# A change to a kernel

A Trainium2 kernel in raw Bass. Each change is traced through the code before it is run; then its result is given, and at the end why.

## The inputs

From the reference program:

~~~python
kernel_name = 'mk_vit_tower_d1_tok_img768_r4_1c338b'
~~~

The reference program's inputs, by name, type and shape:

~~~text
x: float32 [32, 3, 96, 96]
L0_tok_ln1_w: float32 [768]
L0_tok_ln1_b: float32 [768]
L0_tok_W: float32 [768, 192]
L0_tok_b: float32 [192]
L0_tok_ln2_w: float32 [192]
L0_tok_ln2_b: float32 [192]
L0_tok_cls: float32 [1, 192]
L0_tok_pos: float32 [37, 192]
L0_attn_A_re: float32 [192, 64]
L0_attn_A_im: float32 [192, 64]
L0_attn_B_mat: float32 [192, 64]
L0_attn_C_mat: float32 [192, 64]
L0_attn_delta: float32 [192]
L0_ffn_gate_weight: float32 [16, 192]
L0_ffn_Wg: float32 [16, 768, 192]
L0_ffn_Wu: float32 [16, 768, 192]
L0_ffn_Wd: float32 [16, 192, 768]
L0_ffn_Ws_g: float32 [384, 192]
L0_ffn_Ws_u: float32 [384, 192]
L0_ffn_Ws_d: float32 [192, 384]
~~~

## The kernel

This version passes the check below. Parts that the changes do not touch are left out, as marked.

~~~python
from contextlib import ExitStack
import numpy as np
import concourse.bass as bass
from concourse import mybir
F32 = mybir.dt.float32
F32R = mybir.dt.float32r
BF16 = mybir.dt.bfloat16
I32 = mybir.dt.int32
U32 = mybir.dt.uint32
ALU = mybir.AluOpType
ACT = mybir.ActivationFunctionType
P = 128
B, CH, IMG, PATCH = 32, 3, 96, 16
GRID = IMG // PATCH
SP = GRID * GRID
L = SP + 1
D = 192
D2 = D - P
PD = PATCH * PATCH * CH
KC = PD // P
M = B * SP
MT = M // P
N = B * L
NT = -(-N // P)
NLAST = N - (NT - 1) * P
NS = 64
E = 16
CAP = -(-N * 2 // E)
HC = CAP // 2
FE = 4 * D
FT = FE // P
FS = FE // 2
FST = FS // P
EPS = 1e-5
HB = B // 2
HM = HB * SP
LOW, HIGH = 6, 7
EXPS = list(range(LOW)) + [LOW * a for a in range(HIGH)]
SLOT_M = EXPS + [LOW * a for a in range(HIGH)] + [1, 1]
NSLOT = len(SLOT_M)
S_HI, S_SW, S_RE, S_IM = LOW, LOW + HIGH, NSLOT - 2, NSLOT - 1
REP = P // E
BITS = 3
ROUNDS = 10
MAGIC = 1.5 * 2.0 ** 23
TWO_PI = 6.2831850
WG, WU, WK, WD = 0, FE, 2 * FE, 3 * FE
WLEN = 3 * FE + FT * D
SG, SU, SK, SD = 0, FS, 2 * FS, 3 * FS
SLEN = 3 * FS + FST * D
C_ID = 0
C_IOTA = C_ID + P
C_OFF = C_IOTA + CAP
C_SIG = C_OFF + NSLOT
C_BO = C_SIG + 1
C_SCL = C_BO + P
C_TOK = C_SCL + ROUNDS
C_TRI = C_TOK + 4 * NT
C_MAG = C_TRI + P
C_LEN = C_MAG + 1
POOL_FROM = 24
PE_LAGS = 2
IDX_GROUPS = [(0, 2), (2, 4), (4, 6), (6, 8), (8, E)]
UNITS = 18
UNITS_BEFORE = [min(2 * i + 1, UNITS) for i in range(ROUNDS + 1)]
NCOL = 7
def constants():
    f = np.zeros((P, C_LEN), np.float32)
    p = np.arange(P)
    f[:, C_ID:C_ID + P] = np.eye(P)
    f[:, C_IOTA:C_IOTA + CAP] = 1 + np.arange(CAP)
    low = p < NS
    for s in range(NSLOT):
        real = low if s < S_SW else (~low if s < S_RE else np.full(P, s == S_RE))
        f[:, C_OFF + s] = np.where(real, 0.25, 0.0)
    f[:, C_SIG] = np.where(low, 1.0, -1.0)
    f[:, C_BO:C_BO + P] = (p[:, None] % E) == (p[None, :] % E)
    for i in range(ROUNDS):
        f[:, C_SCL + i] = 2.0 ** (BITS * (ROUNDS - 1 - i))
    for t in range(NT):
        n = np.minimum(t * P + p, N - 1)
        b, l = n // L, n % L
        m = np.where(l > 0, b * SP + l - 1, M)
        f[:, C_TOK + 4 * t:C_TOK + 4 * t + 4] = np.stack([n // P, n % P, m // P, m % P], 1)
    f[:, C_TRI:C_TRI + P] = p[:, None] < p[None, :]
    f[:, C_MAG] = MAGIC
    i = np.zeros((P, ROUNDS + MT), np.int32)
    for r in range(ROUNDS):
        i[:, r] = (p // E) << (BITS * (ROUNDS - 1 - r))
    m = np.arange(MT)[None, :] * P + p[:, None]
    i[:, ROUNDS:] = m + m // SP + 1
    return f, i
class Steps:
    def __init__(self, eng, sem):
        self.eng, self.sem, self.n = eng, sem, 0
    def __call__(self, ins):
        ins.then_inc(self.sem, 1)
        self.n += 1
    def settle(self):
        self.eng.wait_ge(self.sem, self.n)
def vit_kernel(nc, xT, xtok, W, lnw, bias_rows, cls, pos0, posm, ssmT, gwT, Wexp, Wsh, cf, ci, out):
    ctx = ExitStack()
    with ctx:
        def sb(name, shape, dt=F32):
            return ctx.enter_context(nc.sbuf_tensor(name, shape, dt))
        def sem(name):
            return ctx.enter_context(nc.semaphore(name))
        x3d = nc.dram_tensor("x3d", [M + 1, D], F32).ap()
        cst = sb("cst", [P, C_LEN])
        csti = sb("csti", [P, ROUNDS + MT], I32)
        ident = cst[:, C_ID:C_ID + P]
        RA = sb("RA", [P, 11840])
        xT_sb = RA[:, 0:KC * M].rearrange("p (c m) -> p c m", c=KC)
# ... lines 114 to 127 left out
        WW = big[:, 0:KC * 2 * D].rearrange("p (c k d) -> p c k d", c=KC, k=2)
# ... lines 129 to 140 left out
        Kt = sb("Kt", [P, 2, LOW * HIGH])
        crow = sb("crow", [1, 2, D])
        clsk = sb("clsk", [P, SP])
# ... lines 144 to 154 left out
        gws = sb("gws", [P, 2, E])
        gw8 = sb("gw8", [P, 2, REP, E])
        S = sb("S", [P, B, L])
        junk = sb("junk", [P, N], BF16)
        bo = sb("bo", [P, P], BF16)
        T = sb("T", [P, 1], I32)
# ... lines 161 to 168 left out
        trib = sb("trib", [P, P], BF16)
        idb = sb("idb", [P, P], BF16)
# ... lines 171 to 173 left out
        R = sb("R", [P, NT, E, NCOL], BF16)
# ... lines 175 to 186 left out
        with ExitStack() as first:
            RB = first.enter_context(nc.sbuf_tensor("RB", [P, 2 * NSLOT * D], F32))
        VA = RB[:, 0:NSLOT * D].rearrange("p (s d) -> p s d", s=NSLOT)
        VB = RB[:, NSLOT * D:2 * NSLOT * D].rearrange("p (s d) -> p s d", s=NSLOT)
# ... lines 191 to 198 left out
        bank = [ctx.enter_context(nc.psum_tensor(f"bank{i}", [P, 512], F32)) for i in range(8)]
        ld_c, ld_w, ld_r, ld_ssm, ld_pos, ld_g, ld_sh = (
            sem(f"ld_{n}") for n in ("c", "w", "r", "ssm", "pos", "g", "sh"))
        ld_xT = [sem(f"ld_xT{i}") for i in range(3)]
        ld_xk = [sem(f"ld_xk{i}") for i in range(3)]
        ld_gu = [sem(f"ld_gu{i}") for i in range(2)]
        ld_wd = [sem(f"ld_wd{i}") for i in range(2)]
        v_own, p_own = sem("v_own"), sem("p_own")
        names = """pool_const ww wwsum wc dim_done theta_done E_done frac_done sin_done zpow co_done H1_done H2_done
            HV_done bp_done k7 k7sb kT ktsb stats1 rs1 z_done z_used cls_h n2_done h_aff mv2_done rs2 mv3_done rs3 u_done u_done2
            uT uT_out uT_out2 diag_done lag_done yp_done y1pe ycls_done y_done yT yT_used mv4_done rs4 x3_done x3_done2 x3T_ps x3T_out
            x3_st sc_ps sc_out cand_s cnt_s cond_s J_s add_s T_s st_ps st_out R_done tb_ps eq_done a_ps seq_done
            sel_done c_ps pos_done oh_done idx_ps idx_done shg_ps shs_done shu_done shh_done shd_ps base_done base_st cls_st
            xg_T xgT_done hhi_done hlo_done dhi_done dlo_done gu_done silu_done h_done o_done ob_done scat""".split()
        s = {n: sem(n) for n in names}
        gath = [sem("gath0"), sem("gath1")]
        block = ctx.enter_context(nc.Block())
        TG = 3
        NG = MT // TG
        chunks = [(0, 384), (384, 384), (768, 385)]
        batches = [(0, 14), (14, 14), (28, 4)]
        ORDER = [MT] + list(range(MT))
        LAGS = [(0, j) for j in range(PE_LAGS)] + [(1, j) for j in range(POOL_FROM)]
        pieces1, pieces2 = [(0, 11), (11, 11), (22, 10)], [(0, 8), (8, 8)]
        Y1_BANK = [2, 3, 7]
        TB0 = NT * E
        Zb = lambda t: bank[[0, 1, 2, 3, 7, 4, 5, 6, 0][t]][:, 0:D]
        Jb = bank[6][:, 0:1]
        NPOOL = SP - POOL_FROM
        def yp(k, buffer=0):
            a = (buffer * (B + HB) + k * B) * NPOOL
            n = HB if k else B
            return RA[:, a:a + n * NPOOL].rearrange("p (b s) -> p b s", s=NPOOL)
        @block.sync
        def _(sp):
            sp.dma_start(ssm[:, :, :], ssmT).then_inc(ld_ssm, 16)
            sp.dma_start(vec[:, :, :], lnw).then_inc(ld_w, 16)
            sp.dma_start(Wr[:, :, :], W.rearrange("(c p) d -> p c d", p=P)).then_inc(ld_w, 16)
            for i in range(NG):
                c = slice(i * TG * P, (i + 1) * TG * P)
                sp.dma_start(xtok_sb[:, i * TG:(i + 1) * TG, :],
                             xtok[c, :].rearrange("(t p) c -> p t c", p=P)).then_inc(ld_xk[i], 16)
                sp.dma_start(xT_sb[:, :, c], xT[:, :, c]).then_inc(ld_xT[i], 16)
            sp.dma_start(bp[:, :, :], posm).then_inc(ld_pos, 16)
            sp.dma_start(wsh[:, :], Wsh).then_inc(ld_sh, 16)
            sp.wait_ge(s["stats1"], MT)
            for e in range(2):
                sp.dma_start(ring[:, e, 0:WD], Wexp[e, :, 0:WD]).then_inc(ld_gu[e], 16)
                sp.dma_start(ring[:, e, WD:WLEN], Wexp[e, :, WD:WLEN]).then_inc(ld_wd[e], 16)
            for i, t in enumerate(ORDER):
                if i <= TG:
                    sp.wait_ge(s["x3_done"], i + 1)
                else:
                    sp.wait_ge(s["x3_done2"], i - TG)
                pp = 1 if t == MT else P
                sp.dma_start(x3d[t * P:t * P + pp, :], u[0:pp, t, :]).then_inc(s["x3_st"], 16)
            sp.wait_ge(s["base_done"], MT + 1)
            sp.dma_start(out[:, 0:1, :].rearrange("b o d -> o b d"),
                         base_cls[:, :].unsqueeze(1).to_broadcast([1, B, D])).then_inc(s["cls_st"], 16)
            with sp.Fori(0, E // 2 - 1) as i:
                for k in range(2):
# ... lines 260 to 266 left out
        def _(pool):
            g_ = nc.gpsimd
            own = Steps(pool, p_own)
            own(g_.memset(ones[:, :], 1.0))
            own(g_.memset(oneb[:, :], 1.0))
            own(g_.memset(half[:, :], -0.5))
            own(g_.memset(T[:, :], 0))
            g_.memset(stok[:, NT - 1, :], -1.0).then_inc(s["pool_const"], 1)
            def inv_std(k, mv, a, b, pp, ready, count, done):
                pool.wait_ge(s[ready], count)
                own(g_.tensor_scalar(rs[0:pp, k, a:b], mv[0:pp, a:b, 1], EPS, None, ALU.add))
                own(g_.tensor_scalar(nm[0:pp, k, a:b], mv[0:pp, a:b, 0], -1.0, None, ALU.mult))
                own.settle()
                own(g_.tensor_tensor(rs[0:pp, k, a:b], rs[0:pp, k, a:b], half[0:pp, a:b], ALU.pow))
                own.settle()
                g_.tensor_tensor(nm[0:pp, k, a:b], nm[0:pp, k, a:b], rs[0:pp, k, a:b],
                                 ALU.mult).then_inc(s[done], 1)
            pool.wait_ge(ld_ssm, 16)
            Are, Aim, Bm, Cm, dl = (ssm[:, i, :] for i in range(5))
            zr, zi = VA[:, S_RE, :], VA[:, S_IM, :]
# ... lines 287 to 289 left out
            own(g_.tensor_tensor(c(5), Bm, Cm, ALU.mult))
            own.settle()
            g_.tensor_tensor(c(3), c(3), c(4), ALU.add).then_inc(s["co_done"], 1)
            pool.wait_ge(ld_c, 32)
            inv_std(0, mv1, 0, TG, P, "stats1", TG, "rs1")
            inv_std(2, mv3, MT, MT + 1, 1, "mv3_done", 1, "rs3")
            inv_std(0, mv1, TG, 2 * TG, P, "stats1", 2 * TG, "rs1")
            pool.wait_ge(ld_pos, 16)
            pool.wait_ge(ld_r, 16)
            g_.tensor_tensor(bp[:, :, :], bp[:, :, :], rows[:, 2, :].unsqueeze(1).to_broadcast([P, MT, D]),
                             ALU.add).then_inc(s["bp_done"], 1)
            inv_std(1, mv2, 0, TG, P, "mv2_done", TG, "rs2")
            pool.wait_ge(s["zpow"], 1)
            own(g_.tensor_tensor(c(2), zr, ones[:, 0:1].to_broadcast([P, D]), ALU.subtract))
            own(g_.tensor_tensor(c(6), zi, Aim, ALU.mult))
            own(g_.tensor_tensor(c(7), zi, Are, ALU.mult))
            own.settle()
            own(g_.tensor_tensor(c(8), c(2), Are, ALU.mult))
            own(g_.tensor_tensor(c(9), c(2), Aim, ALU.mult))
            own.settle()
            own(g_.tensor_tensor(c(8), c(8), c(6), ALU.add))
            g_.tensor_tensor(c(9), c(9), c(7), ALU.subtract).then_inc(s["co_done"], 1)
            inv_std(0, mv1, 2 * TG, 3 * TG, P, "stats1", 3 * TG, "rs1")
            def affine(g):
                a, b = g * TG, (g + 1) * TG
                pool.wait_ge(s["n2_done"], b)
                pool.wait_ge(s["bp_done"], 1)
                own(g_.tensor_tensor(h[:, a:b, :], h[:, a:b, :],
                                     rows[:, 1, :].unsqueeze(1).to_broadcast([P, TG, D]), ALU.mult))
                own.settle()
                g_.tensor_tensor(h[:, a:b, :], h[:, a:b, :], bp[:, a:b, :], ALU.add).then_inc(s["h_aff"], 1)
            def group_std(k, mv, g, ready, extra, done):
                inv_std(k, mv, g * TG, (g + 1) * TG, P, ready, (g + 1) * TG + extra, done)
            affine(0)
            group_std(1, mv2, 1, "mv2_done", 0, "rs2")
            group_std(1, mv2, 2, "mv2_done", 0, "rs2")
            group_std(2, mv3, 0, "mv3_done", 1, "rs3")
            group_std(2, mv3, 1, "mv3_done", 1, "rs3")
            group_std(2, mv3, 2, "mv3_done", 1, "rs3")
            own(g_.tensor_copy(bo[:, :], cst[:, C_BO:C_BO + P]))
            own(g_.tensor_copy(trib[:, :], cst[:, C_TRI:C_TRI + P]))
            own(g_.tensor_copy(idb[:, :], ident))
            own(g_.tensor_copy(
                R[:, :, :, 0:4], cst[:, C_TOK:C_TOK + 4 * NT].rearrange("p (t k) -> p t k", k=4)
                .unsqueeze(2).to_broadcast([P, NT, E, 4])))
            pool.wait_ge(ld_g, 64)
            own(g_.tensor_copy(gw8[:, 0, :, :], gws[:, 0, :].unsqueeze(1).to_broadcast([P, REP, E])))
            g_.tensor_copy(gw8[0:D2, 1, :, :], gws[0:D2, 1, :].unsqueeze(1).to_broadcast([D2, REP, E])
                           ).then_inc(s["pool_const"], 1)
            pool.wait_ge(s["ktsb"], 1)
            pool.wait_ge(s["uT_out"], 5)
            pool.wait_ge(s["uT_out2"], MT - 4)
            for j in range(POOL_FROM, SP):
                w = SP - j
                o = 1 + j % 2 if j > POOL_FROM else 0
                for k, U in enumerate((u1, u2)):
                    nb = HB if k else B
                    own(g_.tensor_tensor(yp(k, o)[:, :, 0:w], U.rearrange("p (b s) -> p b s", s=SP)[:, :, 0:w],
                                         Kt[:, k, j:j + 1].unsqueeze(2).to_broadcast([P, nb, w]), ALU.mult))
                own.settle()
                for k in range(2 if o else 0):
                    y = yp(k)[:, :, j - POOL_FROM:NPOOL]
                    ins = g_.tensor_tensor(y, y, yp(k, o)[:, :, 0:w], ALU.add)
                    if j < SP - 1:
                        own(ins)
                    else:
                        ins.then_inc(s["yp_done"], 1)
            inv_std(3, mv4, MT, MT + 1, 1, "mv4_done", 1, "rs4")
            for g in range(NG):
                group_std(3, mv4, g, "mv4_done", 1, "rs4")
            pool.wait_ge(s["st_out"], 1)
            own(g_.tensor_copy(R[:, :, :, 4], stok[:, :, :]))
            own.settle()
            own(g_.tensor_tensor(sres[:, :, :], stok[:, :, :], R[:, :, :, 4], ALU.subtract))
            own.settle()
            own(g_.tensor_copy(R[:, :, :, 5], sres[:, :, :]))
            own.settle()
            own(g_.tensor_tensor(sres[:, :, :], sres[:, :, :], R[:, :, :, 5], ALU.subtract))
            own.settle()
            g_.tensor_copy(R[:, :, :, 6], sres[:, :, :]).then_inc(s["R_done"], 1)
            for q in range(UNITS // 2):
                c0, n = chunks[q % 3]
                pool.wait_ge(s["shu_done"], q + 1)
                g_.tensor_tensor(hsT[:, q // 3, c0:c0 + n], sg[:, q % 2, 0:n], ug[:, q % 2, 0:n],
                                 ALU.mult).then_inc(s["shh_done"], 1)
            out_rows = out.rearrange("b l d -> (b l) d")
            def row_list(ap):
                return bass.IndirectOffsetOnAxis(ap=ap, axis=0)
            def gather(e):
                for hf in range(2):
                    g_.indirect_dma_start(out=xg[:, e % 2, hf, :], out_offset=None, in_=x3d,
                                          in_offset=row_list(idm[:, e, hf:hf + 1])).then_inc(gath[e % 2], 16)
            def scatter(e):
                pool.wait_ge(s["ob_done"], e + 1)
                if e:
                    pool.wait_ge(s["scat"], 32 * e)
                for hf in range(2):
                    g_.indirect_dma_start(out=out_rows, out_offset=row_list(idn[:, e, hf:hf + 1]),
                                          in_=ob[:, e % 2, hf, :], in_offset=None,
                                          compute_op=ALU.add).then_inc(s["scat"], 16)
            pool.wait_ge(s["x3_st"], 16 * (MT + 1))
            pool.wait_ge(s["idx_done"], 1)
            gather(0)
            gather(1)
            for t in range(MT):
                pool.wait_ge(s["base_done"], t + 1)
                g_.indirect_dma_start(out=out_rows,
                                      out_offset=row_list(csti[:, ROUNDS + t:ROUNDS + t + 1].bitcast(U32)),
                                      in_=base[:, t, :], in_offset=None).then_inc(s["base_st"], 16)
            for e in range(2, E + 3):
                if e < E:
                    pool.wait_ge(s["idx_done"], 1 + sum(e >= a for a, _ in IDX_GROUPS[1:]))
                    pool.wait_ge(s["xg_T"], e - 1)
                    gather(e)
                if e == 3:
                    pool.wait_ge(s["base_st"], 16 * MT)
                    pool.wait_ge(s["cls_st"], 16)
                if e >= 3:
                    scatter(e - 3)
        @block.scalar
        def _(act):
            a_ = nc.scalar.activation
            act.dma_start(cst[:, :], cf).then_inc(ld_c, 16)
            act.dma_start(csti[:, :], ci).then_inc(ld_c, 16)
            act.dma_start(rows[:, :, :], bias_rows.to_broadcast([P, 3, D])).then_inc(ld_r, 16)
            act.dma_start(crow[:, 0, :], cls).then_inc(ld_g, 16)
            act.dma_start(crow[:, 1, :], pos0).then_inc(ld_g, 16)
            act.dma_start(gws[:, 0, :], gwT[0:P, :]).then_inc(ld_g, 16)
            act.dma_start(gws[0:D2, 1, :], gwT[P:D, :]).then_inc(ld_g, 16)
            act.wait_ge(ld_w, 32)
            for c in range(KC):
# ... lines 421 to 429 left out
            act.wait_ge(s["theta_done"], 1)
            a_(VB[:, :, :], VA[:, :, :], ACT.Identity, bias=cst[:, C_MAG:C_MAG + 1]).then_inc(s["theta_done"], 1)
            for i, m in [(i, m) for i, m in enumerate(EXPS) if m]:
                ins = a_(Eb[:, i, :], co[:, 0, :], ACT.Exp, scale=float(m))
# ... lines 434 to 436 left out
            def apply(k, dst, src, t, pp, done):
                a_(dst[0:pp, t, :], src[0:pp, t, :], ACT.Identity, bias=nm[0:pp, k, t:t + 1],
                   scale=rs[0:pp, k, t:t + 1]).then_inc(s[done], 1)
            def apply_group(k, dst, src, g, ready, extra, done):
                act.wait_ge(s[ready], g + 1 + extra)
                for t in range(g * TG, (g + 1) * TG):
                    apply(k, dst, src, t, P, done)
# ... lines 444 to 475 left out
            for n, (k, j) in enumerate(LAGS):
                if n >= 4:
                    act.wait_ge(s["lag_done"], n - 3)
                a_(diag[:, n % 4, :], ident, ACT.Copy, scale=Kt[:, k, j:j + 1]).then_inc(s["diag_done"], 1)
            def evac_x3(i, t):
                act.wait_ge(s["x3T_ps"], i + 1)
                w = P if t < MT else 1
                a_(x3T[:, :, t * P:t * P + w],
                   bank[i % 3][:, 0:2 * P].rearrange("p (k m) -> p k m", k=2)[:, :, 0:w],
                   ACT.Copy).then_inc(s["x3T_out"], 1)
# ... lines 486 to 494 left out
            act.wait_ge(s["sc_ps"], 4)
            a_(S[:, :, 0], bank[7][:, 0:1].to_broadcast([P, B]), ACT.Sigmoid).then_inc(s["sc_out"], 1)
            act.wait_ge(s["pool_const"], 2)
            act.wait_ge(s["st_ps"], 1)
            stp = bank[7][:, 0:NT * E].rearrange("p (t e) -> p t e", e=E)
# ... lines 500 to 509 left out
            def gathered(e, k):
                act.wait_ge(s["xg_T"], e + 1)
                a_(xgT[:, k, :, :], bank[4][:, 0:2 * CAP].rearrange("p (k c) -> p k c", k=2),
                   ACT.Copy).then_inc(s["xgT_done"], 1)
            def silu(e, hf):
                act.wait_ge(s["gu_done"], e * 2 + hf + 1)
                a_(sg[:, hf, :], bank[2 * hf][:, 0:3 * CAP], ACT.Silu).then_inc(s["silu_done"], 1)
            def high(e, k, hf, free=None):
                act.wait_ge(s["h_done"], e * 2 + hf + 1)
                if free is not None:
                    act.wait_ge(s["o_done"], free)
                a_(hhi[:, k, 3 * hf:3 * hf + 3, :], hT[:, k, 3 * hf:3 * hf + 3, :],
                   ACT.Copy).then_inc(s["hhi_done"], 1)
            def high_down(k, ready):
                act.wait_ge(ld_wd[k], ready)
                a_(dhi[:, k, :], ring[:, k, WD:WLEN], ACT.Copy).then_inc(s["dhi_done"], 1)
# ... lines 526 to 533 left out
            high(0, 0, 1)
            def step(e, k, ready, free=None, last=False):
                silu(e, 0)
                high(e, k, 0, free)
                high_down(k, ready)
                if not last:
                    gathered(e + 1, 1 - k)
                silu(e, 1)
                high(e, k, 1)
# ... lines 543 to 549 left out
        def _(dve):
# ... lines 551 to 561 left out
            def apply_group(k, g, ready, done):
                dve.wait_ge(s[ready], g + 2)
                for t in range(g * TG, (g + 1) * TG):
                    v.tensor_scalar(u[:, t, :], h[:, t, :], rs[:, k, t:t + 1], nm[:, k, t:t + 1],
                                    ALU.mult, ALU.add).then_inc(s[done], 1)
            def patch_stats(g, a=0, b=TG):
                dve.wait_ge(ld_xk[g], 16)
                for t in range(g * TG + a, g * TG + b):
                    for k in range(2):
                        own(v.bn_stats(st[:, t, 6 * k:6 * k + 6], xtok_sb[:, t, k * PD // 2:(k + 1) * PD // 2]))
                own.settle()
                for t in range(g * TG + a, g * TG + b):
                    v.bn_aggr(mv1[:, t, :], st[:, t, :]).then_inc(s["stats1"], 1)
            def stats(g, mv, ready):
                for t in range(g * TG, (g + 1) * TG):
                    own(v.bn_stats(st1[:, t, :], h[:, t, :]))
                own.settle()
                for t in range(g * TG, (g + 1) * TG):
                    v.bn_aggr(mv[:, t, :], st1[:, t, :]).then_inc(s[ready], 1)
            def embedded(g):
                dve.wait_ge(s["rs1"], g + 1)
                for t in range(g * TG, (g + 1) * TG):
                    dve.wait_ge(s["z_done"], t + 1)
                    v.scalar_tensor_tensor(h[:, t, :], Zb(t), rs[:, 0, t:t + 1], cbias[:, :],
                                           ALU.mult, ALU.add).then_inc(s["z_used"], 1)
                dve.wait_ge(s["z_used"], (g + 1) * TG)
                stats(g, mv2, "mv2_done")
# ... lines 589 to 603 left out
            dve.wait_ge(s["wwsum"], 1)
            v.scalar_tensor_tensor(Wc[:, :, :], bank[7][:, 0:D].unsqueeze(1).to_broadcast([P, KC, D]),
                                   -1.0 / PD, WW[:, :, 0, :], ALU.mult, ALU.add).then_inc(s["wc"], 1)
            v.tensor_tensor(cbias[:, :], bank[7][:, D:2 * D], rows[:, 0, :], ALU.add).then_inc(s["wc"], 1)
            dve.wait_ge(ld_g, 64)
            v.tensor_tensor(h[0:1, MT, :], crow[:, 0, :], crow[:, 1, :], ALU.add).then_inc(s["cls_h"], 1)
            dve.wait_ge(s["cls_h"], 1)
            own(v.bn_stats(st1[0:1, MT, :], h[0:1, MT, :]))
            own.settle()
            v.bn_aggr(mv3[0:1, MT, :], st1[0:1, MT, :]).then_inc(s["mv3_done"], 1)
            patch_stats(1)
# ... lines 615 to 621 left out
            dve.wait_ge(s["sin_done"], 1)
            v.tensor_tensor(VA[:, 20:22, :], VA[:, 20:22, :], Eb[:, 1:2, :].to_broadcast([P, 2, D]),
                            ALU.mult).then_inc(s["zpow"], 1)
            for a, b, e in ((1, S_HI, 1), (S_HI + 1, S_SW, S_HI + 1), (S_SW + 1, S_RE, S_HI + 1)):
                own(v.tensor_tensor(VA[:, a:b, :], VA[:, a:b, :], Eb[:, e:e + b - a, :], ALU.mult))
            patch_stats(2, 1, TG)
            dve.wait_ge(s["co_done"], 2)
            own(v.scalar_tensor_tensor(co[:, 10, :], co[:, 8, :], cst[:, C_SIG:C_SIG + 1], co[:, 5, :],
                                       ALU.mult, ALU.mult))
            own(v.tensor_tensor(co[:, 11, :], co[:, 9, :], co[:, 5, :], ALU.mult))
            own.settle()
            H1, H2 = VB[:, 0:HIGH, :], VB[:, HIGH:2 * HIGH, :]
            for d in (slice(0, D2), slice(D2, D)):
                w = d.stop - d.start
                own(v.tensor_tensor(H1[:, :, d], VA[:, S_HI:S_HI + HIGH, d],
                                    co[:, 10:11, d].to_broadcast([P, HIGH, w]), ALU.mult))
                own(v.tensor_tensor(H2[:, :, d], VA[:, S_SW:S_SW + HIGH, d],
                                    co[:, 11:12, d].to_broadcast([P, HIGH, w]), ALU.mult))
                own.settle()
                v.tensor_tensor(H1[:, :, d], H1[:, :, d], H2[:, :, d], ALU.add).then_inc(s["HV_done"], 1)
            embedded(1)
            embedded(2)
            tokens(0)
            tokens(1)
            tokens(2)
            dve.wait_ge(s["ktsb"], 1)
            dve.wait_ge(s["uT_out"], 1)
            Y1 = y1.rearrange("p (b s) -> p b s", s=SP)
            Y2 = y2.rearrange("p (b s) -> p b s", s=SP)
            U1 = u1.rearrange("p (b s) -> p b s", s=SP)
            own(v.tensor_scalar(Y1, Kt[:, 0:1, 1:L].to_broadcast([P, B, SP]), ucls[:, 0:1], None, ALU.mult))
            own(v.tensor_scalar(clsk[:, :], Kt[:, 1, 1:L], ucls[:, 1:2], None, ALU.mult))
            v.tensor_tensor(ycls[:, :], ucls[:, :], Kt[:, :, 0], ALU.mult).then_inc(s["ycls_done"], 1)
            apply_group(2, 2, "rs3", "u_done2")
            for i in range(5, MT + 1):
                dve.wait_ge(s["uT"], i + 1)
                ps, lo = bank[4 + i % 3], ORDER[i] * P
                last = v.tensor_copy(u1[:, lo:lo + P], ps[:, 0:P])
                n1 = min(max(HM - lo, 0), P)
                if n1:
                    last = v.tensor_copy(u2[0:D2, lo:lo + n1], ps[0:D2, P:P + n1])
                if n1 < P:
                    last = v.tensor_copy(u2[D2:P, lo + n1 - HM:lo + P - HM], ps[D2:P, P + n1:2 * P])
                last.then_inc(s["uT_out2"], 1)
            dve.wait_ge(s["uT_out"], 5)
            dve.wait_ge(s["uT_out2"], MT - 4)
            for j in range(PE_LAGS, POOL_FROM):
                own.settle()
                own(v.scalar_tensor_tensor(Y1[:, :, j:SP], U1[:, :, 0:SP - j], Kt[:, 0, j:j + 1], Y1[:, :, j:SP],
                                           ALU.mult, ALU.add))
            dve.wait_ge(s["yp_done"], 2)
            own.settle()
            own(v.tensor_tensor(Y1[:, :, POOL_FROM:SP], Y1[:, :, POOL_FROM:SP], yp(0), ALU.add))
            own.settle()
            dve.wait_ge(s["lag_done"], PE_LAGS)
            for q, (b0, nb) in enumerate(pieces1):
                v.tensor_tensor(Y1[:, b0:b0 + nb, :], Y1[:, b0:b0 + nb, :],
                                bank[Y1_BANK[q]][:, 0:nb * SP].rearrange("p (b s) -> p b s", s=SP),
                                ALU.add).then_inc(s["y_done"], 1)
            dve.wait_ge(s["lag_done"], len(LAGS))
            for q, (b0, nb) in enumerate(pieces2):
                own(v.tensor_tensor(Y2[:, b0:b0 + nb, :], clsk[:, :].unsqueeze(1).to_broadcast([P, nb, SP]),
                                    bank[q][:, 0:nb * SP].rearrange("p (b s) -> p b s", s=SP), ALU.add))
            own.settle()
            for q, (b0, nb) in enumerate(pieces2):
                v.tensor_tensor(Y2[:, b0:b0 + nb, POOL_FROM:SP], Y2[:, b0:b0 + nb, POOL_FROM:SP],
                                yp(1)[:, b0:b0 + nb, :], ALU.add).then_inc(s["y_done"], 1)
            def add_y(t, i):
                pp = 1 if t == MT else P
                dve.wait_ge(s["yT"], i + 1)
                v.tensor_tensor(h[0:pp, t, :], h[0:pp, t, :], bank[4 + i % 4][0:pp, 0:D],
                                ALU.add).then_inc(s["yT_used"], 1)
            add_y(MT, 0)
            dve.wait_ge(s["yT_used"], 1)
            own(v.bn_stats(st1[0:1, MT, :], h[0:1, MT, :]))
            own.settle()
            v.bn_aggr(mv4[0:1, MT, :], st1[0:1, MT, :]).then_inc(s["mv4_done"], 1)
            for g in range(NG):
                for t in range(g * TG, (g + 1) * TG):
                    add_y(t, t + 1)
                dve.wait_ge(s["yT_used"], (g + 1) * TG + 1)
                stats(g, mv4, "mv4_done")
            apply_group(3, 1, "rs4", "x3_done2")
            apply_group(3, 2, "rs4", "x3_done2")
            Sf = S[:, :, :].rearrange("p b l -> p (b l)")
            dve.wait_ge(s["sc_out"], 4)
            dve.wait_ge(s["pool_const"], 2)
            v.tensor_tensor(cand[:, :], T[:, :], csti[:, 0:1], ALU.bitwise_or).then_inc(s["cand_s"], 1)
            for i in range(ROUNDS):
                dve.wait_ge(s["cand_s"], i + 1)
                v.tensor_scalar(junk[:, :], Sf, cand[:, :].bitcast(F32), None, ALU.is_ge, ALU.add,
                                accum_out=cnt[:, :]).then_inc(s["cnt_s"], 1)
                dve.wait_ge(s["cnt_s"], i + 1)
                v.tensor_scalar(cond[:, :], cnt[:, :], float(CAP), None, ALU.is_ge).then_inc(s["cond_s"], 1)
                dve.wait_ge(s["J_s"], i + 1)
                v.tensor_scalar(addb[:, :], Jb, -1.0, cst[:, C_SCL + i:C_SCL + i + 1], ALU.add,
                                ALU.mult).then_inc(s["add_s"], 1)
                dve.wait_ge(s["add_s"], i + 1)
# ... lines 720 to 723 left out
            def base_add(t):
                dve.wait_ge(s["shd_ps"], t + 1)
                pp = 1 if t == MT else P
                o = base_cls[:, :] if t == MT else base[:, t, :]
                v.tensor_tensor(o, h[0:pp, t, :], bank[4 + 3 * (t % 2)][0:pp, 0:D],
                                ALU.add).then_inc(s["base_done"], 1)
            dve.wait_ge(s["st_out"], 1)
            dve.wait_ge(s["tb_ps"], 1)
            Tb = bank[7][:, TB0:TB0 + E].unsqueeze(1).to_broadcast([P, NT, E])
            v.tensor_tensor(eqb[:, :, :], stok[:, :, :], Tb, ALU.is_equal).then_inc(s["eq_done"], 1)
            v.tensor_tensor(gtb[:, :, :], stok[:, :, :], Tb, ALU.is_gt).then_inc(s["eq_done"], 1)
# ... lines 735 to 738 left out
            dve.wait_ge(s["seq_done"], 1)
            v.tensor_tensor(flat(selb), flat(selb), flat(gtb), ALU.add).then_inc(s["sel_done"], 1)
            base_add(0)
            dve.wait_ge(s["c_ps"], 1)
            v.tensor_tensor(flat(postok), bank[5][:, 0:NT * E], flat(selb), ALU.mult).then_inc(s["pos_done"], 1)
            dve.wait_ge(s["pos_done"], 1)
            def choice(e):
                v.tensor_tensor(onehot[:, e, :, :],
                                cst[:, C_IOTA:C_IOTA + CAP].unsqueeze(1).to_broadcast([P, NT, CAP]),
                                postok[:, :, e:e + 1].to_broadcast([P, NT, CAP]),
                                ALU.is_equal).then_inc(s["oh_done"], 1)
            def read_idx(g):
# ... lines 751 to 759 left out
                own.settle()
                v.tensor_tensor(scs[:, a:b, :], sc1[:, a:b, :], f(6), ALU.add).then_inc(s["idx_done"], 1)
                dve.wait_ge(s["idx_done"], g + 1)
            choice(0)
# ... lines 764 to 777 left out
            def hidden(e, k, hf):
                dve.wait_ge(s["silu_done"], e * 2 + hf + 1)
                v.tensor_tensor(hT[:, k, 3 * hf:3 * hf + 3, :].rearrange("p f c -> p (f c)"), sg[:, hf, :],
                                bank[2 * hf + 1][:, 0:3 * CAP], ALU.mult).then_inc(s["h_done"], 1)
            def outputs(e, k):
                dve.wait_ge(s["o_done"], e + 1)
                v.tensor_tensor(ob[:, k, :, :], bank[5][0:HC, 0:2 * D].rearrange("p (h d) -> p h d", h=2),
                                scs[:, bass.ds(e, 1), :].rearrange("p o h -> p (o h)").unsqueeze(2)
                                .to_broadcast([HC, 2, D]), ALU.mult).then_inc(s["ob_done"], 1)
            def low(e, k, hf):
                dve.wait_ge(s["hhi_done"], e * 2 + hf + 1)
                f = slice(3 * hf, 3 * hf + 3)
                v.tensor_tensor(hlo[:, k, f, :], hT[:, k, f, :], hhi[:, k, f, :].bitcast(F32),
                                ALU.subtract).then_inc(s["hlo_done"], 1)
            def low_down(e, k):
                dve.wait_ge(s["dhi_done"], e + 1)
                v.tensor_tensor(dlo[:, k, :], ring[:, k, WD:WLEN], dhi[:, k, :].bitcast(F32),
                                ALU.subtract).then_inc(s["dlo_done"], 1)
            def step(e, k, choices=(), scat=None, group=None):
                hidden(e, k, 0)
                for c in choices[:1]:
# ... lines 799 to 830 left out
        def _(pe):
            t_ = nc.tensor
            def both_halves(o, src, idt):
                t_.transpose(o, src[:, D2:D], idt)
                return t_.transpose(o[0:D2, :], src[:, P:D], idt)
            pe.wait_ge(s["pool_const"], 1)
            for c in range(KC):
                pe.wait_ge(s["ww"], c + 1)
# ... lines 839 to 850 left out
            for d in range(D):
                b_, o = divmod(d, 64)
                if d in (0, D2):
                    pe.wait_ge(s["HV_done"], 1 + d // D2)
                if o == 0:
                    pe.wait_ge(s["z_used"], b_ + 2)
# ... lines 857 to 860 left out
            def ready(name, i, n):
                if i < n:
                    pe.wait_ge(s[name], i + 1)
                else:
                    pe.wait_ge(s[name + "2"], i - n + 1)
            def u_channels(i):
# ... lines 867 to 873 left out
                if t < MT:
                    t_.transpose(ps[:, 0:P], u[:, t, 0:P], ident)
                    if t * P < HM and (t + 1) * P > HM:
                        both_halves(ps[:, P:2 * P], u[:, t, :], ident).then_inc(s["uT"], 1)
                    elif t * P < HM:
                        t_.transpose(ps[0:D2, P:2 * P], u[:, t, P:D], ident).then_inc(s["uT"], 1)
                    else:
                        t_.transpose(ps[:, P:2 * P], u[:, t, D2:D], ident).then_inc(s["uT"], 1)
                else:
                    t_.transpose(ps[:, 0:1], u[0:1, MT, 0:P], ident[0:1, 0:1])
                    both_halves(ps[:, 1:2], u[0:1, MT, :], ident[0:1, 0:1]).then_inc(s["uT"], 1)
            pe.wait_ge(s["k7sb"], 3)
            pe.wait_ge(ld_c, 32)
            K7v = K7[:, :].rearrange("p (d b) -> p b d", b=LOW)
            for b_ in range(LOW):
                t_.transpose(bank[7][:, b_ * HIGH:(b_ + 1) * HIGH], K7v[:, b_, 0:P], ident[0:HIGH, 0:HIGH])
                o = LOW * HIGH + b_ * HIGH
                mm = both_halves(bank[7][:, o:o + HIGH], K7v[:, b_, :], ident[0:HIGH, 0:HIGH])
            mm.then_inc(s["kT"], 1)
            pe.wait_ge(s["z_used"], MT)
            for i in range(MT + 1):
                u_channels(i)
            pe.wait_ge(s["uT_out"], 5)
            pe.wait_ge(s["uT_out2"], MT - 4)
            pe.wait_ge(s["z_used"], MT)
            U = [u1.rearrange("p (b s) -> p b s", s=SP), u2.rearrange("p (b s) -> p b s", s=SP)]
            for n, (k, j) in enumerate(LAGS):
                pe.wait_ge(s["diag_done"], n + 1)
                for q, (b0, nb) in enumerate(pieces2 if k else pieces1):
                    o = bank[q if k else Y1_BANK[q]][:, 0:nb * SP].rearrange("p (b s) -> p b s", s=SP)
                    mm = t_.matmul(o[:, :, j:SP], diag[:, n % 4, :], U[k][:, b0:b0 + nb, 0:SP - j],
                                   start=(j == 0), stop=(j == (POOL_FROM if k else PE_LAGS) - 1))
                mm.then_inc(s["lag_done"], 1)
            pe.wait_ge(s["ycls_done"], 1)
            t_.transpose(bank[4][0:1, 0:P], ycls[:, 0:1], ident)
            t_.transpose(bank[4][0:1, P:D], ycls[0:D2, 1:2], ident[0:D2, 0:D2]).then_inc(s["yT"], 1)
            pe.wait_ge(s["y_done"], len(pieces1) + len(pieces2))
            for t in range(MT):
                i = t + 1
                ps = bank[4 + i % 4]
                if i >= 4:
                    pe.wait_ge(s["yT_used"], i - 3)
                t_.transpose(ps[:, 0:P], y1[:, t * P:(t + 1) * P], ident)
                lo, hi = t * P, (t + 1) * P
                if hi <= HM:
                    mm = t_.transpose(ps[:, P:D], y2[0:D2, lo:hi], ident[0:D2, 0:D2])
                elif lo >= HM:
                    mm = t_.transpose(ps[:, P:D], y2[D2:P, lo - HM:hi - HM], ident[D2:P, D2:P])
                else:
                    n1 = HM - lo
                    t_.transpose(ps[0:n1, P:D], y2[0:D2, lo:HM], ident[0:D2, 0:D2])
                    mm = t_.matmul(ps[n1:P, P:D], y2[D2:P, 0:P - n1], ident[D2:P, D2:P], start=True, stop=True)
                mm.then_inc(s["yT"], 1)
            def x3_channels(i):
                t = ORDER[i]
                ready("x3_done", i, 1 + TG)
                ps = bank[i % 3]
                if i >= 3:
                    pe.wait_ge(s["x3T_out"], i - 2)
                pp = P if t < MT else 1
                t_.transpose(ps[:, 0:pp], u[0:pp, t, 0:P], ident[0:pp, 0:pp])
                both_halves(ps[:, P:P + pp], u[0:pp, t, :], ident[0:pp, 0:pp]).then_inc(s["x3T_ps"], 1)
            g0 = gw8[:, 0, :, :].rearrange("p r e -> p (r e)")
            g1 = gw8[0:D2, 1, :, :].rearrange("p r e -> p (r e)")
            def scores(c, o):
                t_.matmul(o, g0, x3T[:, 0, c], start=True, stop=False)
                t_.matmul(o, g1, x3T[0:D2, 1, c], start=False, stop=True).then_inc(s["sc_ps"], 1)
            for i in range(MT + 1):
                x3_channels(i)
            pe.wait_ge(s["pool_const"], 2)
            pe.wait_ge(s["yT_used"], MT + 1)
            for q, (b0, nb) in enumerate(batches):
                pe.wait_ge(s["x3T_out"], 1 + -(-(b0 + nb) * SP // P))
                scores(slice(b0 * SP, (b0 + nb) * SP), bank[3 + q][:, 0:nb * SP])
            scores(slice(M, M + 1), bank[7][:, 0:1])
            pe.wait_ge(s["sc_out"], 4)
            Sf = S[:, :, :].rearrange("p b l -> p (b l)")
            for t in range(NT):
                n = min(P, N - t * P)
                mm = t_.transpose(bank[7][0:n, t * E:(t + 1) * E], Sf[0:E, t * P:t * P + n], ident[0:E, 0:E])
            mm.then_inc(s["st_ps"], 1)
            def unit(i):
                q, up = i // 2, i % 2
                f, (c0, n) = q // 3, chunks[q % 3]
                if q >= 2 and not up:
                    pe.wait_ge(s["shu_done"], q - 1)
                o, c = bank[2 * up + q % 2][:, 0:n], slice(c0, c0 + n)
                a, k = (SU if up else SG) + f * P, SK + f * P
                half_ = slice(D2, P) if up else slice(0, D2)
                t_.matmul(o, wsh[:, a:a + P], x3T[:, 0, c], start=True, stop=False)
                t_.matmul(o, wsh[half_, k:k + P], x3T[half_, 1, c], start=False, stop=True).then_inc(s["shg_ps"], 1)
            pe.wait_ge(ld_sh, 16)
            unit(0)
            for i in range(ROUNDS):
                pe.wait_ge(s["cond_s"], i + 1)
                t_.matmul(Jb, bo[:, :], cond[:, :], start=True, stop=True).then_inc(s["J_s"], 1)
                for j in range(UNITS_BEFORE[i], UNITS_BEFORE[i + 1]):
                    unit(j)
            pe.wait_ge(s["st_out"], 1)
            pe.wait_ge(s["T_s"], ROUNDS)
            t_.transpose(bank[7][:, TB0:TB0 + E], T[0:E, 0:1].bitcast(F32).to_broadcast([E, P]),
                         ident[0:E, 0:E]).then_inc(s["tb_ps"], 1)
            def running(o, x, last):
                xf = x[:, :, :].rearrange("p t e -> p (t e)")
                t_.matmul(o, trib[:, :], xf, start=True, stop=False)
                for t in range(NT - 1):
                    t_.matmul(o[:, (t + 1) * E:], oneb[:, :], x[:, t:t + 1, :].to_broadcast([P, NT - 1 - t, E]),
                              start=False, stop=False, skip_group_check=True)
                return t_.matmul(o, idb[:, :], xf, start=False, stop=last)
# ... lines 983 to 1004 left out
            def base_product(t):
                n = P if t < MT else 1
                ps = bank[4 + 3 * (t % 2)]
                if t >= 2:
                    pe.wait_ge(s["base_done"], t - 1)
                for f in range(FST):
                    mm = t_.matmul(ps[0:n, 0:D], hsT[:, f, t * P:t * P + n], wsh[:, SD + f * D:SD + (f + 1) * D],
                                   start=(f == 0), stop=(f == FST - 1))
                mm.then_inc(s["shd_ps"], 1)
# ... lines 1014 to 1032 left out
            def xpose(k, gathered):
                pe.wait_ge(gath[k], gathered)
                for hf in range(2):
                    c = hf * HC
                    t_.transpose(bank[4][:, c:c + HC], xg[:, k, hf, 0:P], ident[0:HC, 0:HC])
                    mm = both_halves(bank[4][:, CAP + c:CAP + c + HC], xg[:, k, hf, :], ident[0:HC, 0:HC])
                mm.then_inc(s["xg_T"], 1)
            def gate_up(k, hf):
                G, U = bank[2 * hf], bank[2 * hf + 1]
# ... lines 1042 to 1057 left out
            def down(k, e1):
                pe.wait_ge(s["dlo_done"], e1)
                pe.wait_ge(s["hlo_done"], e1 * 2)
                for hf in range(2):
                    o, c = bank[5][0:HC, hf * D:(hf + 1) * D], slice(hf * HC, (hf + 1) * HC)
                    for f in range(FT):
                        w = slice(f * D, (f + 1) * D)
                        t_.matmul(o, hhi[:, k, f, c], dhi[:, k, w], start=(f == 0), stop=False)
                        t_.matmul(o, hhi[:, k, f, c], dlo[:, k, w], start=False, stop=False)
                        mm = t_.matmul(o, hlo[:, k, f, c], dhi[:, k, w], start=False, stop=(f == FT - 1))
                mm.then_inc(s["o_done"], 1)
# ... lines 1069 to 1116 left out
_IN = ["xT", "xtok", "W", "lnw", "bias_rows", "cls", "pos0", "posm", "ssmT", "gwT", "Wexp", "Wsh", "cf", "ci"]
def kernel(**inputs):
# ... lines 1119 to 1123 left out
    def by_feature(w, n):
        t = np.swapaxes(w, -1, -2)
        return t[..., 0:P, :], t[..., P:D, :]
    def packed(wg, wu, wd, tiles):
        g0, g1 = by_feature(wg, 0)
        u0, u1 = by_feature(wu, 0)
        d = np.swapaxes(wd, -1, -2)
        d = d.reshape(d.shape[:-2] + (tiles, P, D))
        d = np.moveaxis(d, -3, -2).reshape(d.shape[:-3] + (P, tiles * D))
        return np.concatenate([g0, u0, np.concatenate([g1, u1], -2), d], -1)
# ... lines 1134 to 1154 left out
    for name in _IN:
        arr = np.ascontiguousarray(data[name])
        arrays[f"in_{name}"] = arr
        args.append(nc.dram_tensor(f"in_{name}", arr.shape, mybir.dt.from_np(arr.dtype), kind="ExternalInput").ap())
    args.append(nc.dram_tensor("out_0", (B, L, D), F32, kind="ExternalOutput").ap())
# ... lines 1160 to 1163 left out
~~~

## The check

Each version is built for the chip and then run in the instruction-level simulator with its race detector on. The run must end, and the outputs must be finite and agree with the reference within bounds. A version can fail by a data race, a semaphore race, a deadlock, NaN or inf, wrong values, a read of memory that it has not written, or a refusal by the build. The simulator fills memory that was never written with NaN and refuses most reads of bytes that still belong to an earlier tile.

## Change 1, to the kernel above

~~~diff
--- before.py
+++ after.py
@@ -59,6 +59,7 @@
 C_MAG = C_TRI + P
 C_LEN = C_MAG + 1
 POOL_FROM = 24
+SPLIT = 13
 PE_LAGS = 2
 IDX_GROUPS = [(0, 2), (2, 4), (4, 6), (6, 8), (8, E)]
 UNITS = 18
@@ -648,6 +649,8 @@
             dve.wait_ge(s["uT_out"], 1)
             Y1 = y1.rearrange("p (b s) -> p b s", s=SP)
             Y2 = y2.rearrange("p (b s) -> p b s", s=SP)
+            YB = RA[:, 3 * (B + HB) * NPOOL:3 * (B + HB) * NPOOL + B * (SP - SPLIT)].rearrange(
+                "p (b s) -> p b s", b=B)
             U1 = u1.rearrange("p (b s) -> p b s", s=SP)
             own(v.tensor_scalar(Y1, Kt[:, 0:1, 1:L].to_broadcast([P, B, SP]), ucls[:, 0:1], None, ALU.mult))
             own(v.tensor_scalar(clsk[:, :], Kt[:, 1, 1:L], ucls[:, 1:2], None, ALU.mult))
@@ -665,27 +668,35 @@
                 last.then_inc(s["uT_out2"], 1)
             dve.wait_ge(s["uT_out"], 5)
             dve.wait_ge(s["uT_out2"], MT - 4)
-            for j in range(PE_LAGS, POOL_FROM):
-                own.settle()
-                own(v.scalar_tensor_tensor(Y1[:, :, j:SP], U1[:, :, 0:SP - j], Kt[:, 0, j:j + 1], Y1[:, :, j:SP],
-                                           ALU.mult, ALU.add))
+            own.settle()
+            for i in range(SPLIT - PE_LAGS):
+                for j, y, o in ((PE_LAGS + i, Y1, 0), (SPLIT + i, YB, SPLIT)):
+                    if j >= POOL_FROM:
+                        continue
+                    if i:
+                        dve.wait_ge(v_own, own.n - 1)
+                    if j == SPLIT:
+                        own(v.tensor_scalar(YB, U1[:, :, 0:SP - j], Kt[:, 0, j:j + 1], None, ALU.mult))
+                    else:
+                        own(v.scalar_tensor_tensor(y[:, :, j - o:], U1[:, :, 0:SP - j], Kt[:, 0, j:j + 1],
+                                                   y[:, :, j - o:], ALU.mult, ALU.add))
+            own.settle()
+            own(v.tensor_tensor(Y1[:, :, SPLIT:SP], Y1[:, :, SPLIT:SP], YB, ALU.add))
+            dve.wait_ge(s["lag_done"], len(LAGS))
+            for q, (b0, nb) in enumerate(pieces2):
+                own(v.tensor_tensor(Y2[:, b0:b0 + nb, :], clsk[:, :].unsqueeze(1).to_broadcast([P, nb, SP]),
+                                    bank[q][:, 0:nb * SP].rearrange("p (b s) -> p b s", s=SP), ALU.add))
             dve.wait_ge(s["yp_done"], 2)
             own.settle()
+            for q, (b0, nb) in enumerate(pieces2):
+                v.tensor_tensor(Y2[:, b0:b0 + nb, POOL_FROM:SP], Y2[:, b0:b0 + nb, POOL_FROM:SP],
+                                yp(1)[:, b0:b0 + nb, :], ALU.add).then_inc(s["y_done"], 1)
             own(v.tensor_tensor(Y1[:, :, POOL_FROM:SP], Y1[:, :, POOL_FROM:SP], yp(0), ALU.add))
             own.settle()
-            dve.wait_ge(s["lag_done"], PE_LAGS)
             for q, (b0, nb) in enumerate(pieces1):
                 v.tensor_tensor(Y1[:, b0:b0 + nb, :], Y1[:, b0:b0 + nb, :],
                                 bank[Y1_BANK[q]][:, 0:nb * SP].rearrange("p (b s) -> p b s", s=SP),
                                 ALU.add).then_inc(s["y_done"], 1)
-            dve.wait_ge(s["lag_done"], len(LAGS))
-            for q, (b0, nb) in enumerate(pieces2):
-                own(v.tensor_tensor(Y2[:, b0:b0 + nb, :], clsk[:, :].unsqueeze(1).to_broadcast([P, nb, SP]),
-                                    bank[q][:, 0:nb * SP].rearrange("p (b s) -> p b s", s=SP), ALU.add))
-            own.settle()
-            for q, (b0, nb) in enumerate(pieces2):
-                v.tensor_tensor(Y2[:, b0:b0 + nb, POOL_FROM:SP], Y2[:, b0:b0 + nb, POOL_FROM:SP],
-                                yp(1)[:, b0:b0 + nb, :], ALU.add).then_inc(s["y_done"], 1)
             def add_y(t, i):
                 pp = 1 if t == MT else P
                 dve.wait_ge(s["yT"], i + 1)
@@ -907,8 +918,8 @@
             pe.wait_ge(s["ycls_done"], 1)
             t_.transpose(bank[4][0:1, 0:P], ycls[:, 0:1], ident)
             t_.transpose(bank[4][0:1, P:D], ycls[0:D2, 1:2], ident[0:D2, 0:D2]).then_inc(s["yT"], 1)
-            pe.wait_ge(s["y_done"], len(pieces1) + len(pieces2))
             for t in range(MT):
+                pe.wait_ge(s["y_done"], len(pieces2) + 1 + sum((t + 1) * P > (b0 + nb) * SP for b0, nb in pieces1))
                 i = t + 1
                 ps = bank[4 + i % 4]
                 if i >= 4:
~~~

### Trace

1. Hunks in order.
 - `SPLIT = 13` is a new constant.
 - `YB` is a new DVE view of `RA`, from float column 3*(32+16)*12 = 1728, length 32*23 = 736, so 1728..2464.
 - The serial loop over j = 2..23 becomes two interleaved chains, into `Y1` and `YB`, ordered by `v_own` at `own.n - 1`. A merge into `Y1[:, :, SPLIT:SP]` follows.
 - The Y2 additions (banks 0, 1) and the wait `lag_done` >= 26 move ahead of `yp_done`. Both Y2 `y_done` increments now precede the three Y1 ones (banks 2, 3, 7). The wait `lag_done` >= `PE_LAGS` is removed.
 - On PE, the single wait `y_done` >= 5 becomes a per-t wait inside `for t in range(MT)`, ahead of the transposes into `bank[4 + i % 4]`.

2. Does `YB` overlap `yp`? `yp(k, buffer)` starts at (buffer*48 + k*32)*12. The last is yp(1, 2), starting at 128*12 = 1536 with 16*12 = 192 columns, so it ends at 1728, where `YB` begins. The older tenant `xT_sb` covers 0..6912 and feeds the embedding products. DVE passed `dve.wait_ge(s["z_done"], t + 1)` for all nine tiles in `embedded`, well before. `RA` views on lines 114 to 127 are left out and are not guessed at.

3. Are the lags covered, with equal shapes? i = 0 gives j = 2 and 13; i = 5 gives 7 and 18; i = 10 gives 12 and 23. `j >= POOL_FROM` never fires, so j = 2..23 occur once each. For j = 18, `y[:, :, 5:]` of `YB` has 18 columns and `U1[:, :, 0:18]` has 18. For j = 7, Y1 has 29 and U1 has 29. `YB` gets its first write from the j = 13 `tensor_scalar` over all 23 columns, so no column is read unwritten.

4. Does `own.n - 1` order each chain? Let n0 be the count after the settle. j = 2 makes n0+1 and j = 13 makes n0+2. Before j = 3 the wait is n0+1, so j = 2 has finished. Before j = 14 the count is n0+3 and the wait is n0+2, so j = 13 has finished. The instruction still in flight belongs to the other chain and touches the other buffer. The Trainium skill's TensorE page calls the VectorE queue strict FIFO, and all `v_own` increments come from that queue. At i = 10, j = 23 waits for j = 22 in the same way. `own.settle()` then closes both chains before the merge, and the merge is settled before `yp(0)` is added. The two chains are sound.

5. Can the moved Y2 block stall or read too early? `lag_done` reaches 26 from PE's lag loop, which needs ACT's `diag_done` and the `uT_out2` increments DVE has already given; the printed lag loops do not wait on the moved block. Waiting for 26 also covers the removed wait for 2, so banks 2, 3 and 7 hold finished sums before Y1 reads them. The Y2 additions are settled by `own.settle()` after `yp_done` >= 2, ahead of the in-place pool-column additions. Those two give `y_done` = 1, 2; the Y1 pieces then give 3, 4, 5.

6. Does the new PE wait cover the `y1` and `y2` bytes read? Piece ends are 11*36 = 396, 792 and 1152. t = 0: 128 exceeds none, wait 3. t = 2: 384 exceeds none, wait 3. t = 3: 512 > 396, wait 4. t = 6: 896 > 792, wait 5. t = 8: 1152 > 1152 is false for the last piece, wait 5. Columns of `y1` are therefore complete for each tile, and `y2` is complete from 2 onward. The SBUF side holds, and the largest wait equals the five increments available.

7. The old wait for 5 also protected what PE overwrites in PSUM. Which banks do the early tiles write? With i = t + 1: t = 0 writes bank 5, t = 1 bank 6, t = 2 bank 7, t = 3 bank 4. The guard `if i >= 4: pe.wait_ge(s["yT_used"], i - 3)` is inactive for t = 0, 1, 2.

8. Who still reads bank 7 then? `Y1_BANK = [2, 3, 7]`, and piece q = 2, (22, 10), reads `bank[Y1_BANK[q]][:, 0:nb * SP]`, which is columns 0..360 of bank 7. Its completion is the fifth `y_done`. PE at t = 2 waits only for `y_done` >= 3, the end of piece 0.
 - It then runs `t_.transpose(ps[:, 0:P], y1[:, t * P:(t + 1) * P], ident)` into bank 7 columns 0..128.
 - As hi = 384 <= 576, a second transpose writes columns 128..192.
 - Both ranges lie inside the 360 columns DVE has yet to read.

9. Does anything else put the t = 2 writes behind piece 2? Between the two, PE meets only its `y_done` waits, both valued 3 for t = 1 and t = 2, and the transposes of t = 0 and t = 1, which fill banks 5 and 6. No other printed wait stands there. DVE after piece 0 still has piece 1 (396 elements per partition, bank 3) and then piece 2 to run, with no wait on PE. Nothing orders the write against the read. The PSUM page of the Trainium skill says the hardware does not arbitrate two engines on one bank and quadrant; overlap raises a collision and the reader gets wrong data.

10. Remaining tiles: t = 3 (bank 4) waits `yT_used` >= 1, from `add_y(MT, 0)`, which DVE issues after all Y1 pieces. Banks 5 and 6 are not read by the Y pieces, and their `u` evacuations ended before the lag phase. Banks 0 and 1 are next rewritten in `x3_channels`, after `x3_done`. Bank 7 at t = 2 is the one exposed place.

11. Weighing: the chains, the view and the reordered Y2 block close; the finer PE wait counts `y1` columns but drops the release of bank 7. The unordered PE write against DVE's piece 2 read is there on every schedule. Possible wrong values in `Y1` follow from it and rank behind it. The forecast is a data race on PSUM bank 7.

Verdict before the run: it fails with a data race (chance of passing: 4 in 100).

### Result

The version failed with a data race.

~~~text
PsumBankConflict: PSUM bank conflict (core 0): PE WRITE(bank7) and the earlier DVE READ(bank7) both use PSUM bank 7, partitions 0-31, and nothing orders them: the earlier instruction is DVE instruction #146 and engine PE is only synchronized with DVE instructions through #144.
Prior Instruction I-1237 : DVE TensorTensor out=[dt.float32@conv_set+1944:[[3456, 128], [1, 360]]] in=[dt.float32@conv_set+1944:[[3456, 128], [1, 360]], dt.float32@bank7_set:[[512, 128], [1, 360]]] op=AluOpType.add  update:S[y_done]++1
Current Instruction I-2088 :  PE Matmult wait:S[y_done]>=3 out=[dt.float32@bank7_set:[[512, 128], [1, 128]]] in=[dt.float32@cst_set:[[606, 128], [1, 128]], dt.float32@conv_set+1408:[[3456, 128], [1, 128]]] start_tensor_calc=True stop_tensor_calc=True is_transpose=True tile_size=(128, 128) tile_position=(0, 0) 
~~~

## Trying a fix

Step 8 found this fault. I-2088 is PE's transpose of `y1` columns 256..384 into bank 7 after `y_done` >= 3; I-1237 is DVE #146, the 360-column piece whose completion makes `y_done` 5. Bank 7 must belong to piece 0, whose completion makes 3; this keeps the early start.

~~~diff
--- before.py
+++ after.py
@@ -222,5 +222,5 @@
         LAGS = [(0, j) for j in range(PE_LAGS)] + [(1, j) for j in range(POOL_FROM)]
         pieces1, pieces2 = [(0, 11), (11, 11), (22, 10)], [(0, 8), (8, 8)]
-        Y1_BANK = [2, 3, 7]
+        Y1_BANK = [7, 2, 3]
         TB0 = NT * E
         Zb = lambda t: bank[[0, 1, 2, 3, 7, 4, 5, 6, 0][t]][:, 0:D]
~~~

PE's lag matmuls and DVE's reads share `Y1_BANK`, so both move. Piece 0 needs 396 columns, within 512, and its third `y_done` now releases bank 7 before t = 2. Banks 2 and 3 are rewritten only after PE has waited for 5. All three pieces start behind the same `diag_done` wait, so an earlier first write to bank 7 adds nothing. Left-out users of `Y1_BANK` or of `YB`'s bytes in `RA` remain the risk; it is small. Chance of passing: 90 in 100.

The patched version passed the check.

The run confirms that the new bank order removes the conflict and leaves the check nothing else to report; the patched version was not run on a chip. The patch cures the fault by real order, with no added wait and every part of the change kept. "Bank 7 must belong to piece 0" is too strong: a wait for `y_done` >= 5 at t = 2 would also order the pair, at the cost of the early start there. The printed code shows no other place to mend.

## Why change 1 failed

The deciding rule, from the message and the PSUM page of the Trainium skill: accesses by two engines to one bank and quadrant must be ordered, whichever bytes they touch. Before the change the single wait for `len(pieces1) + len(pieces2)` ordered every Y read of PSUM before the first tile's transposes.

A chip would be exposed too, since it does not arbitrate such overlap. Whether the two accesses overlap in time on a chip is not run.

The trace in hindsight. The forecast of the trace was right, by the right cause; steps 7 to 9 decided it, and they hold. Step 2 left the `RA` views on left-out lines open, and step 10's remark on banks 5 and 6 leans on partly left-out evacuation code. The patched version keeps the `YB` chains, the moved Y2 block and the per-tile wait, so under this check those doubts close; for the chip they are not settled by it.

To carry over. When one wait for all increments is split into per-tile waits, check each tile's PSUM output bank against other engines' reads and writes of that bank that may still be pending at that count, as well as the SBUF columns the tile needs.
